# A change to a kernel

A Trainium2 kernel in Tile for eight cores. Each change is traced through the code before it is run; then its result is given, and at the end why.

## The inputs

From the reference program:

~~~python
kernel_name = 'mk_metaformer_d1_conv_nchw128_661d36'
_drawn_inputs = setup_float32
def setup_float32(seed: int = 0):
    np.random.seed(seed)
    _w = jnp.asarray
    def _rec_inputs():
        import jax
        import jax.numpy as jnp
        _gk = jax.random.key(0)
        x = 7.22e-05 + 1 * jax.random.normal(jax.random.fold_in(_gk, 1), (16, 128, 64, 64), jnp.float32)
        return x
    x = _rec_inputs()
    def _L0_conv_setup():
        import jax, jax.numpy as jnp
        import numpy as np
        from jax import lax
        DN = ('NCHW', 'OIHW', 'NCHW')
        key = jax.random.key(0)
        k1, k2, k3 = jax.random.split(key, 3)
        B, C, H, W = (16, 128, 64, 64)
        hid, ker = (128, 3)
        x = jax.random.normal(k1, (B, C, H, W), dtype=jnp.float32)
        W_is = jax.random.normal(k2, (4 * hid, C, 1, ker), dtype=jnp.float32) * 0.02
        b_is = jnp.zeros((4 * hid,), dtype=jnp.float32)
        W_ss = jax.random.normal(k3, (4 * hid, hid, 1, ker), dtype=jnp.float32) * 0.02
        b_ss = jnp.zeros((4 * hid,), dtype=jnp.float32)
        return {'x': x, 'W_is': W_is, 'b_is': b_is, 'W_ss': W_ss, 'b_ss': b_ss}
    _L0_conv_all = _L0_conv_setup()
    _L0_conv_in = {k: v for k, v in _L0_conv_all.items() if k in ('W_is', 'b_is', 'W_ss', 'b_ss', )}
    del _L0_conv_all
    def _L0_ffn_setup():
        import jax, jax.numpy as jnp
        import numpy as np
        BN_EPS = 1e-05
        key = jax.random.key(0)
        k1, k2, k3 = jax.random.split(key, 3)
        B, T, I, H = (64, 2048, 128, 128)
        x = jax.random.normal(k1, (B, T, I), dtype=jnp.float32)
        W = jax.random.normal(k2, (H, I), dtype=jnp.float32) * (1.0 / np.sqrt(I))
        V = jnp.linalg.qr(jax.random.normal(k3, (H, H), dtype=jnp.float32))[0]
        gamma = jnp.ones((H,), dtype=jnp.float32)
        beta = jnp.zeros((H,), dtype=jnp.float32)
        return {'x': x, 'W': W, 'V': V, 'gamma': gamma, 'beta': beta}
    _L0_ffn_all = _L0_ffn_setup()
    _L0_ffn_in = {k: v for k, v in _L0_ffn_all.items() if k in ('W', 'V', 'gamma', 'beta', )}
    del _L0_ffn_all
    return {
        "x": x,
        "L0_conv_W_is": _L0_conv_in["W_is"],
        "L0_conv_b_is": _L0_conv_in["b_is"],
        "L0_conv_W_ss": _L0_conv_in["W_ss"],
        "L0_conv_b_ss": _L0_conv_in["b_ss"],
        "L0_ffn_W": _L0_ffn_in["W"],
        "L0_ffn_V": _L0_ffn_in["V"],
        "L0_ffn_gamma": _L0_ffn_in["gamma"],
        "L0_ffn_beta": _L0_ffn_in["beta"],
    }
def setup_float32(seed=0):
    import zlib
    import numpy as np
    out = dict(_drawn_inputs(seed))
    spreads = {'L0_conv_b_is': (0.0, 0.1),
     'L0_conv_b_ss': (0.0, 0.1),
     'L0_ffn_gamma': (1.0, 0.551),
     'L0_ffn_beta': (0.0, 0.41)}
    factors = {'L0_conv_W_ss': 4.143}
    for name, (base, spread) in spreads.items():
        noise = np.random.default_rng([zlib.crc32(name.encode()), seed]).standard_normal(out[name].shape)
        drawn = base * np.exp(spread * noise) if base else spread * noise
        out[name] = jnp.asarray(drawn.astype(out[name].dtype))
    for name, factor in factors.items():
        out[name] = (out[name] * factor).astype(out[name].dtype)
    return out
def setup_inputs():
    return {k: jnp.asarray(v).astype(jnp.bfloat16) for k, v in setup_float32(0).items()}
~~~

## The kernel

This version passes the check below.

~~~python
import concourse.bass as bass
from concourse import mybir
from concourse.libnrt import PhysicalAddress, get_dma_mask_from_physical, logical_to_physical_core_id
from concourse.masks import make_identity
BF = mybir.dt.bfloat16
F32 = mybir.dt.float32
ALU = mybir.AluOpType
ACTF = mybir.ActivationFunctionType
ET = mybir.EngineType
NB = 2
HR, WC = 64, 64
NT = HR * WC
HP = 68
XP = 66
WARM = 8
L = 8
NG = 4
GT = NB * NT // NG
GC = GT // L
def input_shard_spec():
    return {"x": (("core_a", "core_b", "hbm"), None, None, None)}
def kernel(tc, ins, outs):
    nc = tc.nc
    x_d = ins["x"].rearrange("b c h w -> c b (h w)")
    out_d = outs[0].rearrange("b c h w -> b c (h w)")
    pid = nc.partition_id()
    with (
        tc.sbuf_pool(name="const", bufs=1) as cp,
        tc.sbuf_pool(name="big", bufs=1) as bp,
        tc.sbuf_pool(name="work", bufs=2) as wp,
        tc.psum_pool(name="ps", bufs=1) as pp,
    ):
        X = bp.tile([128, NB, NT], BF, name="X")
        XY = bp.tile([128, NB, HR, XP], BF, name="XY")
        H = bp.tile([128, NB, HR, HP], BF, name="H")
        TH = bp.tile([128, NB, NT + WARM], BF, name="TH")
        GA = bp.tile([128, 7, NB * NT], BF, name="GA")
        Y = bp.tile([128, NB, NT], BF, name="Y")if False else None
        Yv = XY[:].rearrange("p b h w -> p (b h w)")
        wis = cp.tile([128, 4, 128, 3], BF, name="wis")
        wss = cp.tile([128, 4, 128, 3], BF, name="wss")
        for b in range(NB):
            nc.sync.dma_start(out=X[:, b, 0:512], in_=x_d[:, b, 0:512])
        nc.scalar.dma_start(out=wis[:], in_=ins["L0_conv_W_is"].rearrange("(g o) c u k -> o g (c u) k", g=4))
        nc.scalar.dma_start(out=wss[:], in_=ins["L0_conv_W_ss"].rearrange("(g o) c u k -> o g (c u) k", g=4))
        bias2 = cp.tile([128, 2, 4], BF, name="bias2")
        nc.gpsimd.dma_start(out=bias2[:, 0, :], in_=ins["L0_conv_b_is"].rearrange("(g o) -> o g", g=4))
        nc.gpsimd.dma_start(out=bias2[:, 1, :], in_=ins["L0_conv_b_ss"].rearrange("(g o) -> o g", g=4))
        wv = cp.tile([128, 2, 128], BF, name="wv")
        nc.gpsimd.dma_start(out=wv[:, 0, :], in_=ins["L0_ffn_W"][:, :])
        nc.gpsimd.dma_start(out=wv[:, 1, :], in_=ins["L0_ffn_V"][:, :])
        gb = cp.tile([128, 2], BF, name="gb")
        nc.gpsimd.dma_start(out=gb[:, 0:1], in_=ins["L0_ffn_gamma"].rearrange("(o u) -> o u", u=1))
        nc.gpsimd.dma_start(out=gb[:, 1:2], in_=ins["L0_ffn_beta"].rearrange("(o u) -> o u", u=1))
        for q in range(1, 8):
            for b in range(NB):
                nc.sync.dma_start(out=X[:, b, q * 512:(q + 1) * 512], in_=x_d[:, b, q * 512:(q + 1) * 512])
        ident = cp.tile([128, 128], BF, name="ident")
        make_identity(nc, ident[:])
        cen = cp.tile([128, 128], BF, name="cen")
        nc.vector.tensor_scalar(out=cen[:], in0=ident[:], scalar1=1.0 / 128, scalar2=None, op0=ALU.subtract)
        onec = cp.tile([128, 1], BF, name="onec")
        nc.vector.memset(onec[:], 1.0 / 128)
        nc.gpsimd.memset(H[:, :, :, 0:2], 0.0)
        nc.gpsimd.memset(H[:, :, :, 66:68], 0.0)
        nc.gpsimd.memset(XY[:, :, :, 0:2], 0.0)
        mhalf = cp.tile([128, 8], F32, name="mhalf")
        nc.vector.memset(mhalf[:], -0.5)
        wadj = cp.tile([128, 4, 2, 128], BF, name="wadj")
        bsum = cp.tile([128, 4], F32, name="bsum")
        nc.vector.tensor_tensor(out=bsum[:], in0=bias2[:, 0, :], in1=bias2[:, 1, :], op=ALU.add)
        for k in range(2):
            nc.vector.tensor_tensor(
                out=wadj[:, :, k, :], in0=wis[:, :, :, k],
                in1=wis[:, :, 0:1, k].to_broadcast([128, 4, 128]), op=ALU.subtract)
        nc.vector.memset(wadj[:, :, 0, 0:1], 0.0)
        nc.vector.tensor_copy(out=wadj[:, :, 1, 0:1], in_=bsum[:].rearrange("p (g u) -> p g u", u=1))
        wT = cp.tile([128, 4, 5, 128], BF, name="wT")
        for g in range(4):
            pt = pp.tile([128, 8, 128], BF, name=f"tag{g % 4}")
            for j in range(5):
                src = wadj[:, g, j, :] if j < 2 else wss[:, g, :, j - 2]
                nc.tensor.transpose(pt[:, j, :], src, ident[:])
            nc.vector.tensor_copy(out=wT[:, g], in_=pt[:, 0:5, :])
        wvT = cp.tile([128, 2, 128], BF, name="wvT")
        pt = pp.tile([128, 8, 128], BF, name="tag4")
        for j in range(2):
            nc.tensor.transpose(pt[:, j, :], wv[:, j, :], ident[:])
        nc.vector.tensor_copy(out=wvT[:], in_=pt[:, 0:2, :])
        def layernorm(src, dst, eps):
            d = pp.tile([128, 512], F32, name="tag4")
            nc.tensor.matmul(d[:], cen[:], src, start=True, stop=True)
            sq = wp.tile([128, 512], BF, name="sq")
            nc.scalar.activation(sq[:], d[:], ACTF.Square)
            v = pp.tile([128, 512], F32, name="tag6")
            for j in range(4):
                nc.tensor.matmul(v[:, j:j + 1], sq[:, j * 128:(j + 1) * 128], onec[:], start=True, stop=True)
            r = wp.tile([128, 4], BF, name="r")
            ve = wp.tile([128, 4], F32, name="ve")
            nc.vector.tensor_scalar(out=ve[:], in0=v[:, 0:4], scalar1=eps, scalar2=None, op0=ALU.add)
            nc.gpsimd.tensor_tensor(out=r[:], in0=ve[:], in1=mhalf[:, 0:4], op=ALU.pow)
            rb = pp.tile([128, 512], F32, name="tag5")
            for j in range(4):
                nc.tensor.matmul(rb[:, j * 128:(j + 1) * 128], r[:, j:j + 1].to_broadcast([128, 128]), ident[:],
                                 start=True, stop=True)
            rs = wp.tile([128, 512], BF, name="rs")
            nc.scalar.copy(rs[:], rb[:])
            nc.vector.tensor_tensor(out=dst, in0=d[:].rearrange("p (a w) -> p a w", w=dst.shape[-1]) if len(dst.shape) == 3 else d[:],
                                    in1=rs[:].rearrange("p (a w) -> p a w", w=dst.shape[-1]) if len(dst.shape) == 3 else rs[:], op=ALU.mult)
        def ln_x(b, k):
            layernorm(X[:, b, k * 512:(k + 1) * 512], XY[:, b, k * 8:(k + 1) * 8, 2:66], 1e-6)
            nc.gpsimd.memset(XY[0:1, b, k * 8:(k + 1) * 8, 2:66], 1.0)
        bns = cp.tile([128, 16, 6], F32, name="bns")
        def ln_t(b, k):
            blk = X[:, b, k * 512:(k + 1) * 512].rearrange("p (a w) -> p a w", w=64)
            nc.gpsimd.tensor_tensor(out=blk, in0=blk, in1=H[:, b, k * 8:(k + 1) * 8, 2:66], op=ALU.add)
            th = TH[:, b, WARM + k * 512:WARM + (k + 1) * 512]
            layernorm(X[:, b, k * 512:(k + 1) * 512], th, 1e-5)
            wx = pp.tile([128, 512], F32, name="tag7")
            nc.tensor.matmul(wx[:], wvT[:, 0, :], th, start=True, stop=True)
            nc.vector.bn_stats(out=bns[:, b * 8 + k, :], in_=wx[:])
        cst = [None] * NB
        def lstm_step(b, s):
            A = pp.tile([128, 2, 64], F32, name=f"tag{2 * b}")
            B = pp.tile([128, 2, 64], F32, name=f"tag{2 * b + 1}")
            place = [(0, A, 0), (1, A, 1), (3, B, 0), (2, B, 1)]
            for g, t, q in place:
                nc.tensor.matmul(t[:, q], wT[:, g, 1, :], XY[:, b, s, 2:66], start=(q == 0), stop=False)
                nc.tensor.matmul(t[:, q], wT[:, g, 0, :], XY[:, b, s, 1:65], start=False, stop=(s == 0 and q == 1))
            if s:
                for g, t, q in place:
                    for k in range(3):
                        nc.tensor.matmul(t[:, q], wT[:, g, 2 + k, :], H[:, b, s - 1, 1 + k:65 + k],
                                         start=False, stop=(k == 2 and q == 1))
            sif = wp.tile([128, 2, 64], BF, name=f"sif{b}")
            gg = wp.tile([128, 64], BF, name=f"gg{b}")
            oo = wp.tile([128, 64], BF, name=f"oo{b}")
            nc.scalar.activation(sif[:], A[:], ACTF.Sigmoid)
            nc.scalar.activation(gg[:], B[:, 0], ACTF.Tanh)
            nc.scalar.activation(oo[:], B[:, 1], ACTF.Sigmoid)
            c = wp.tile([128, 64], F32, name=f"c{b}")
            if s:
                fc = wp.tile([128, 64], F32, name=f"fc{b}")
                ig = wp.tile([128, 64], F32, name=f"ig{b}")
                nc.vector.tensor_tensor(out=fc[:], in0=sif[:, 1], in1=cst[b][:], op=ALU.mult)
                nc.vector.tensor_tensor(out=ig[:], in0=sif[:, 0], in1=gg[:], op=ALU.mult)
                nc.vector.tensor_tensor(out=c[:], in0=fc[:], in1=ig[:], op=ALU.add)
            else:
                nc.vector.tensor_tensor(out=c[:], in0=sif[:, 0], in1=gg[:], op=ALU.mult)
            cst[b] = c
            th = wp.tile([128, 64], BF, name=f"th{b}")
            nc.scalar.activation(th[:], c[:], ACTF.Tanh)
            nc.vector.tensor_tensor(out=H[:, b, s, 2:66], in0=oo[:], in1=th[:], op=ALU.mult)
        for b in range(NB):
            ln_x(b, 0)
        for s in range(HR):
            for b in range(NB):
                lstm_step(b, s)
            k = s // 8
            if s % 8 in (1, 4) and k + 1 < 8:
                ln_x(0 if s % 8 == 1 else 1, k + 1)
            if s % 8 in (2, 5) and k >= 1:
                ln_t(0 if s % 8 == 2 else 1, k - 1)
        for b in range(NB):
            ln_t(b, 7)
        mv = cp.tile([128, 2], F32, name="mv")
        nc.vector.bn_aggr(out=mv[:], in_=bns[:].rearrange("p a b -> p (a b)"))
        m2 = cp.tile([128, 1], F32, name="m2")
        nc.vector.tensor_tensor(out=m2[:], in0=mv[:, 0:1], in1=mv[:, 0:1], op=ALU.mult)
        nc.vector.tensor_tensor(out=mv[:, 1:2], in0=mv[:, 1:2], in1=m2[:], op=ALU.add)
        allmv = cp.tile([128, 8, 2], F32, name="allmv")
        with tc.collective(replica_groups=[list(range(8))], shared_outs=[allmv[:], GA[:]], sems=1 + NG) as cc:
            inc = cc.remote_dma_broadcast_einops(allmv[:], mv[:], remote_sem=cc.sems[0], repeat="R p c -> S p R c")
            cc.wait_inc(cc.sems[0], inc, acquire=[allmv[:]])
            tot = cp.tile([128, 2], F32, name="tot")
            nc.vector.tensor_reduce(out=tot[:], in_=allmv[:].rearrange("p r c -> p c r"), axis=mybir.AxisListType.X, op=ALU.add)
            nc.vector.tensor_scalar(out=tot[:], in0=tot[:], scalar1=1.0 / 8, scalar2=None, op0=ALU.mult)
            gm2 = cp.tile([128, 1], F32, name="gm2")
            nc.vector.tensor_tensor(out=gm2[:], in0=tot[:, 0:1], in1=tot[:, 0:1], op=ALU.mult)
            va = cp.tile([128, 1], F32, name="va")
            nc.vector.tensor_tensor(out=va[:], in0=tot[:, 1:2], in1=gm2[:], op=ALU.subtract)
            nc.vector.tensor_scalar(out=va[:], in0=va[:], scalar1=1e-5, scalar2=None, op0=ALU.add)
            nc.gpsimd.tensor_tensor(out=va[:], in0=va[:], in1=mhalf[:, 0:1], op=ALU.pow)
            sc = cp.tile([128, 1], F32, name="sc")
            nc.vector.tensor_tensor(out=sc[:], in0=va[:], in1=gb[:, 0:1], op=ALU.mult)
            mb = cp.tile([128, 1], F32, name="mb")
            nc.vector.tensor_tensor(out=mb[:], in0=tot[:, 0:1], in1=sc[:], op=ALU.mult)
            bb = cp.tile([128, 1], F32, name="bb")
            nc.vector.tensor_tensor(out=bb[:], in0=gb[:, 1:2], in1=mb[:], op=ALU.subtract)
            dg = cp.tile([128, 2, 128], BF, name="dg")
            hi = cp.tile([128, 1], BF, name="hi")
            nc.vector.tensor_copy(out=hi[:], in_=sc[:])
            lo = cp.tile([128, 1], F32, name="lo")
            nc.vector.tensor_tensor(out=lo[:], in0=sc[:], in1=hi[:], op=ALU.subtract)
            nc.vector.tensor_scalar(out=dg[:, 0], in0=ident[:], scalar1=sc[:], scalar2=None, op0=ALU.mult)
            nc.vector.tensor_scalar(out=dg[:, 1], in0=ident[:], scalar1=lo[:], scalar2=None, op0=ALU.mult)
            wps = pp.tile([128, 128], F32, name="tag4")
            nc.tensor.matmul(wps[:], wv[:, 0, :], dg[:, 0], start=True, stop=False)
            nc.tensor.matmul(wps[:], wv[:, 0, :], dg[:, 1], start=False, stop=True)
            wsT = cp.tile([128, 128], BF, name="wsT")
            nc.vector.tensor_copy(out=wsT[:], in_=wps[:])
            CPB = NT // L
            YP = NT + L
            y0 = cp.tile([128, GC], BF, name="y0")
            nc.gpsimd.memset(y0[:], 0.5)
            def ycol(b, first, n):
                base = b * YP + L - 1 + first
                return Yv[:, base:base + (n - 1) * L + 1:L]
            for b in range(NB):
                nc.gpsimd.memset(Yv[:, b * YP + L - 1:b * YP + L], 0.0)
                nc.gpsimd.memset(TH[:, b, 0:WARM], 0.0)
            prev = [y0] * NG
            for w in range(WARM + L):
                for g in range(NG):
                    b, half = divmod(g, NG // NB)
                    k0 = half * GC
                    p = pp.tile([128, GC], F32, name=f"tag{2 * g + w % 2}")
                    tb = k0 * L + w
                    nc.tensor.matmul(p[:], wsT[:], TH[:, b, tb:tb + (GC - 1) * L + 1:L], start=True, stop=False)
                    if w <= WARM:
                        if w < WARM:
                            rhs = prev[g][:]
                        else:
                            rhs = ycol(b, k0 * L, GC)
                    else:
                        rhs = ycol(b, k0 * L + w - WARM, GC)
                    nc.tensor.matmul(p[:], wvT[:, 1, :], rhs, start=False, stop=True)
                    if w < WARM - 1:
                        yn = wp.tile([128, GC], BF, name=f"yw{g}")
                        nc.scalar.activation(yn[:], p[:], ACTF.Sigmoid, bias=bb[:])
                        prev[g] = yn
                    elif w == WARM - 1:
                        s0 = 1 if k0 == 0 else 0
                        nc.scalar.activation(ycol(b, (k0 + s0) * L, GC - s0), p[:, s0:], ACTF.Sigmoid, bias=bb[:])
                    else:
                        nc.scalar.activation(ycol(b, k0 * L + w - WARM + 1, GC), p[:], ACTF.Sigmoid, bias=bb[:])
            for g in range(NG):
                b, half = divmod(g, NG // NB)
                t0 = half * GT
                nc.vector.tensor_tensor(out=X[:, b, t0:t0 + GT], in0=X[:, b, t0:t0 + GT],
                                        in1=Yv[:, b * YP + L + t0:b * YP + L + t0 + GT], op=ALU.add)
            for arm in tc.SwitchCoreId([ET.Pool, ET.SP]):
                rank = arm.logical % 8
                first = logical_to_physical_core_id(arm.logical - rank, arm.node_id_4, trn_type="TRN2")
                if rank:
                    dst = PhysicalAddress.from_phys(first, node_id=arm.node_id_4)
                    mask = get_dma_mask_from_physical(int(arm) % 128, first)
                    for g in range(NG):
                        b, half = divmod(g, NG // NB)
                        t0 = half * GT
                        cc.remote_dma(GA[:, rank - 1, g * GT:(g + 1) * GT], X[:, b, t0:t0 + GT], remote_sem=cc.sems[1 + g],
                                      pid=dst.pnc, routing_id=dst.rid, dma_engine_mask=mask)
                else:
                    total = sum(bin(get_dma_mask_from_physical(
                        logical_to_physical_core_id(arm.logical + r, arm.node_id_4, trn_type="TRN2"), first)).count("1")
                        for r in range(1, 8))
                    for g in range(NG):
                        b, half = divmod(g, NG // NB)
                        t0 = half * GT
                        nc.sync.dma_start(out=out_d[b, :, t0:t0 + GT], in_=X[:, b, t0:t0 + GT])
                    for g in range(NG):
                        b, half = divmod(g, NG // NB)
                        t0 = half * GT
                        cc.wait_inc(cc.sems[1 + g], total, acquire=[GA[:, :, g * GT:(g + 1) * GT]])
                        for r in range(1, 8):
                            nc.sync.dma_start(out=out_d[2 * r + b, :, t0:t0 + GT], in_=GA[:, r - 1, g * GT:(g + 1) * GT])
~~~

## The check

Each version is built for the chip and then run in the instruction-level simulator with its race detector on. The run must end, and the outputs must be finite and agree with the reference within bounds. A version can fail by a data race, a semaphore race, a deadlock, NaN or inf, wrong values, a read of memory that it has not written, or a refusal by the build. The simulator fills memory that was never written with NaN and refuses most reads of bytes that still belong to an earlier tile. Tile gives a tile its slot at its first write; tiles of one tag take their slots in the order in which the code first writes them, while other ready work may be reordered; a deadlock over slots is found when the kernel is built.

## Change 1, to the kernel above

~~~diff
--- before.py
+++ after.py
@@ -29,140 +29,307 @@
         tc.sbuf_pool(name="big", bufs=1) as bp,
         tc.sbuf_pool(name="work", bufs=2) as wp,
         tc.psum_pool(name="ps", bufs=1) as pp,
+        tc.tile_pool(name="dram", bufs=2, space=bass.MemoryType.DRAM) as dp,
     ):
         X = bp.tile([128, NB, NT], BF, name="X")
         XY = bp.tile([128, NB, HR, XP], BF, name="XY")
         H = bp.tile([128, NB, HR, HP], BF, name="H")
         TH = bp.tile([128, NB, NT + WARM], BF, name="TH")
         GA = bp.tile([128, 7, NB * NT], BF, name="GA")
-        Y = bp.tile([128, NB, NT], BF, name="Y")if False else None
         Yv = XY[:].rearrange("p b h w -> p (b h w)")
+        def load_x(eng, b, lo, hi):
+            eng.dma_start(out=X[:, b, lo:hi], in_=x_d[:, b, lo:hi])
         wis = cp.tile([128, 4, 128, 3], BF, name="wis")
         wss = cp.tile([128, 4, 128, 3], BF, name="wss")
+        wis_d = ins["L0_conv_W_is"].rearrange("(g o) c u k -> o g (c u) k", g=4)
+        wss_d = ins["L0_conv_W_ss"].rearrange("(g o) c u k -> o g (c u) k", g=4)
+        bias2 = cp.tile([128, 2, 4], BF, name="bias2")
+        wv = cp.tile([128, 2, 128], BF, name="wv")
+        gb = cp.tile([128, 2], BF, name="gb")
+        load_x(nc.sync, 0, 0, 512)
+        nc.scalar.dma_start(out=wis[:], in_=wis_d)
+        load_x(nc.sync, 1, 0, 512)
+        nc.scalar.dma_start(out=wss[:], in_=wss_d)
+        nc.sync.dma_start(out=bias2[:, 0, :], in_=ins["L0_conv_b_is"].rearrange("(g o) -> o g", g=4))
+        nc.sync.dma_start(out=bias2[:, 1, :], in_=ins["L0_conv_b_ss"].rearrange("(g o) -> o g", g=4))
         for b in range(NB):
-            nc.sync.dma_start(out=X[:, b, 0:512], in_=x_d[:, b, 0:512])
-        nc.scalar.dma_start(out=wis[:], in_=ins["L0_conv_W_is"].rearrange("(g o) c u k -> o g (c u) k", g=4))
-        nc.scalar.dma_start(out=wss[:], in_=ins["L0_conv_W_ss"].rearrange("(g o) c u k -> o g (c u) k", g=4))
-        bias2 = cp.tile([128, 2, 4], BF, name="bias2")
-        nc.gpsimd.dma_start(out=bias2[:, 0, :], in_=ins["L0_conv_b_is"].rearrange("(g o) -> o g", g=4))
-        nc.gpsimd.dma_start(out=bias2[:, 1, :], in_=ins["L0_conv_b_ss"].rearrange("(g o) -> o g", g=4))
-        wv = cp.tile([128, 2, 128], BF, name="wv")
-        nc.gpsimd.dma_start(out=wv[:, 0, :], in_=ins["L0_ffn_W"][:, :])
-        nc.gpsimd.dma_start(out=wv[:, 1, :], in_=ins["L0_ffn_V"][:, :])
-        gb = cp.tile([128, 2], BF, name="gb")
-        nc.gpsimd.dma_start(out=gb[:, 0:1], in_=ins["L0_ffn_gamma"].rearrange("(o u) -> o u", u=1))
-        nc.gpsimd.dma_start(out=gb[:, 1:2], in_=ins["L0_ffn_beta"].rearrange("(o u) -> o u", u=1))
-        for q in range(1, 8):
-            for b in range(NB):
-                nc.sync.dma_start(out=X[:, b, q * 512:(q + 1) * 512], in_=x_d[:, b, q * 512:(q + 1) * 512])
+            load_x(nc.sync, b, 512, 1536)
+        for b in range(NB):
+            load_x(nc.sync, b, 1536, 4096)
+        nc.sync.dma_start(out=wv[:, 0, :], in_=ins["L0_ffn_W"][:, :])
+        nc.sync.dma_start(out=wv[:, 1, :], in_=ins["L0_ffn_V"][:, :])
+        nc.sync.dma_start(out=gb[:, 0:1], in_=ins["L0_ffn_gamma"].rearrange("(o u) -> o u", u=1))
+        nc.sync.dma_start(out=gb[:, 1:2], in_=ins["L0_ffn_beta"].rearrange("(o u) -> o u", u=1))
+        warm = cp.tile([128, 1], F32, name="warm")
+        nc.vector.memset(warm[:], 0.0)
+        nc.scalar.activation(warm[:], warm[:], ACTF.Sigmoid)
         ident = cp.tile([128, 128], BF, name="ident")
         make_identity(nc, ident[:])
         cen = cp.tile([128, 128], BF, name="cen")
         nc.vector.tensor_scalar(out=cen[:], in0=ident[:], scalar1=1.0 / 128, scalar2=None, op0=ALU.subtract)
+        nident = cp.tile([128, 128], BF, name="nident")
+        nc.vector.tensor_scalar(out=nident[:], in0=ident[:], scalar1=-1.0, scalar2=None, op0=ALU.mult)
         onec = cp.tile([128, 1], BF, name="onec")
         nc.vector.memset(onec[:], 1.0 / 128)
+        mhalf = cp.tile([128, 8], F32, name="mhalf")
+        nc.vector.memset(mhalf[:], -0.5)
+        bm = cp.tile([128, 4, 128], BF, name="bm")
+        nc.vector.memset(bm[:], 0.0)
+        nc.vector.memset(XY[:, :, :, 0:2], 0.0)
+        nc.vector.memset(XY[96:128, :, 0:8, 2:66], 1.0)
         nc.gpsimd.memset(H[:, :, :, 0:2], 0.0)
         nc.gpsimd.memset(H[:, :, :, 66:68], 0.0)
-        nc.gpsimd.memset(XY[:, :, :, 0:2], 0.0)
-        mhalf = cp.tile([128, 8], F32, name="mhalf")
-        nc.vector.memset(mhalf[:], -0.5)
-        wadj = cp.tile([128, 4, 2, 128], BF, name="wadj")
-        bsum = cp.tile([128, 4], F32, name="bsum")
-        nc.vector.tensor_tensor(out=bsum[:], in0=bias2[:, 0, :], in1=bias2[:, 1, :], op=ALU.add)
-        for k in range(2):
-            nc.vector.tensor_tensor(
-                out=wadj[:, :, k, :], in0=wis[:, :, :, k],
-                in1=wis[:, :, 0:1, k].to_broadcast([128, 4, 128]), op=ALU.subtract)
-        nc.vector.memset(wadj[:, :, 0, 0:1], 0.0)
-        nc.vector.tensor_copy(out=wadj[:, :, 1, 0:1], in_=bsum[:].rearrange("p (g u) -> p g u", u=1))
+        nc.gpsimd.memset(XY[96:128, :, 8:24, 2:66], 1.0)
+        nc.vector.tensor_tensor(out=bm[:, :, 127], in0=bias2[:, 0, :], in1=bias2[:, 1, :], op=ALU.add)
         wT = cp.tile([128, 4, 5, 128], BF, name="wT")
-        for g in range(4):
-            pt = pp.tile([128, 8, 128], BF, name=f"tag{g % 4}")
-            for j in range(5):
-                src = wadj[:, g, j, :] if j < 2 else wss[:, g, :, j - 2]
-                nc.tensor.transpose(pt[:, j, :], src, ident[:])
-            nc.vector.tensor_copy(out=wT[:, g], in_=pt[:, 0:5, :])
-        wvT = cp.tile([128, 2, 128], BF, name="wvT")
-        pt = pp.tile([128, 8, 128], BF, name="tag4")
-        for j in range(2):
-            nc.tensor.transpose(pt[:, j, :], wv[:, j, :], ident[:])
-        nc.vector.tensor_copy(out=wvT[:], in_=pt[:, 0:2, :])
-        def layernorm(src, dst, eps):
-            d = pp.tile([128, 512], F32, name="tag4")
+        ptag = ["o0", "g0", "o1", "g1", "a0", "a1"]
+        def bank(tag, shape, dt=F32):
+            return pp.tile(shape, dt, name=tag)
+        def prep_is(g):
+            pt = bank(ptag[g % 2], [128, 2, 128])
+            for k in range(2):
+                nc.tensor.matmul(pt[:, k], wis[:, g, :, k], ident[:], start=(k == 0), stop=False)
+                nc.tensor.matmul(pt[:, k], wis[:, g, 127:128, k].to_broadcast([128, 128]), nident[:],
+                                 start=False, stop=False)
+            nc.tensor.matmul(pt[:, 1], bm[:, g, :], ident[:], start=False, stop=True)
+            nc.vector.tensor_copy(out=wT[:, g, 0:2], in_=pt[:])
+        def prep_ss(g):
+            pt = bank(ptag[2 + g % 2], [128, 8, 128], BF)
+            for k in range(3):
+                nc.tensor.transpose(pt[:, k, :], wss[:, g, :, k], ident[:])
+            nc.scalar.copy(wT[:, g, 2:5], pt[:, 0:3, :])
+        def ln_fast(src, dst, eps, n, parts, dtag, rtag):
+            q = n // 128
+            d = bank(dtag, [128, n])
             nc.tensor.matmul(d[:], cen[:], src, start=True, stop=True)
-            sq = wp.tile([128, 512], BF, name="sq")
+            sq = wp.tile([128, n], BF, name="sq")
             nc.scalar.activation(sq[:], d[:], ACTF.Square)
-            v = pp.tile([128, 512], F32, name="tag6")
-            for j in range(4):
+            rows = (lambda t: t[0:parts].rearrange("p (a w) -> p a w", w=64)) if len(dst.shape) == 3 else (lambda t: t[0:parts])
+            nc.scalar.copy(dst, rows(d[:]))
+            v = bank("E", [128, q])
+            for j in range(q):
                 nc.tensor.matmul(v[:, j:j + 1], sq[:, j * 128:(j + 1) * 128], onec[:], start=True, stop=True)
-            r = wp.tile([128, 4], BF, name="r")
-            ve = wp.tile([128, 4], F32, name="ve")
-            nc.vector.tensor_scalar(out=ve[:], in0=v[:, 0:4], scalar1=eps, scalar2=None, op0=ALU.add)
-            nc.gpsimd.tensor_tensor(out=r[:], in0=ve[:], in1=mhalf[:, 0:4], op=ALU.pow)
-            rb = pp.tile([128, 512], F32, name="tag5")
-            for j in range(4):
+            ve = wp.tile([128, q], F32, name="vef")
+            r = wp.tile([128, q], BF, name="rf")
+            nc.vector.tensor_scalar(out=ve[:], in0=v[:], scalar1=eps, scalar2=None, op0=ALU.add)
+            nc.gpsimd.tensor_tensor(out=r[:], in0=ve[:], in1=mhalf[:, 0:q], op=ALU.pow)
+            rb = bank(rtag, [128, n])
+            for j in range(q):
                 nc.tensor.matmul(rb[:, j * 128:(j + 1) * 128], r[:, j:j + 1].to_broadcast([128, 128]), ident[:],
                                  start=True, stop=True)
-            rs = wp.tile([128, 512], BF, name="rs")
-            nc.scalar.copy(rs[:], rb[:])
-            nc.vector.tensor_tensor(out=dst, in0=d[:].rearrange("p (a w) -> p a w", w=dst.shape[-1]) if len(dst.shape) == 3 else d[:],
-                                    in1=rs[:].rearrange("p (a w) -> p a w", w=dst.shape[-1]) if len(dst.shape) == 3 else rs[:], op=ALU.mult)
-        def ln_x(b, k):
-            layernorm(X[:, b, k * 512:(k + 1) * 512], XY[:, b, k * 8:(k + 1) * 8, 2:66], 1e-6)
-            nc.gpsimd.memset(XY[0:1, b, k * 8:(k + 1) * 8, 2:66], 1.0)
-        bns = cp.tile([128, 16, 6], F32, name="bns")
-        def ln_t(b, k):
-            blk = X[:, b, k * 512:(k + 1) * 512].rearrange("p (a w) -> p a w", w=64)
-            nc.gpsimd.tensor_tensor(out=blk, in0=blk, in1=H[:, b, k * 8:(k + 1) * 8, 2:66], op=ALU.add)
-            th = TH[:, b, WARM + k * 512:WARM + (k + 1) * 512]
-            layernorm(X[:, b, k * 512:(k + 1) * 512], th, 1e-5)
-            wx = pp.tile([128, 512], F32, name="tag7")
-            nc.tensor.matmul(wx[:], wvT[:, 0, :], th, start=True, stop=True)
-            nc.vector.bn_stats(out=bns[:, b * 8 + k, :], in_=wx[:])
+            nc.vector.tensor_tensor(out=dst, in0=dst, in1=rows(rb[:]), op=ALU.mult)
+        def xcols(b, r0, nr):
+            return X[:, b, r0 * 64:(r0 + nr) * 64]
+        def thcols(b, r0, nr):
+            return TH[:, b, WARM + r0 * 64:WARM + (r0 + nr) * 64]
+        bns = cp.tile([128, 32, 6], F32, name="bns")
+        nbn = [0]
+        def tok_add(b, r0, nr):
+            blk = xcols(b, r0, nr).rearrange("p (a w) -> p a w", w=64)
+            nc.gpsimd.tensor_tensor(out=blk, in0=blk, in1=H[:, b, r0:r0 + nr, 2:66], op=ALU.add)
+        from collections import defaultdict
+        jobs = defaultdict(list)
+        def at(step, slot, fn):
+            jobs[(step, slot)].append(fn)
+        def run(step, slot):
+            for fn in jobs.pop((step, slot), []):
+                fn()
+        def plan_unit(st, kind, s, q, b, r0):
+            box = {}
+            def f_cen():
+                box["d"] = bank("D", [128, 256])
+                nc.tensor.matmul(box["d"][:], cen[:], xcols(b, r0, 4), start=True, stop=True)
+            def f_sq():
+                box["sq"] = wp.tile([128, 256], BF, name="sq")
+                nc.scalar.activation(box["sq"][:], box["d"][:], ACTF.Square)
+            def f_cp():
+                if kind == "x":
+                    nc.scalar.copy(XY[0:127, b, r0:r0 + 4, 2:66], box["d"][0:127].rearrange("p (a w) -> p a w", w=64))
+                else:
+                    nc.scalar.copy(thcols(b, r0, 4), box["d"][:])
+            def f_v():
+                box["v"] = bank("E", [128, 2])
+                for j in range(2):
+                    nc.tensor.matmul(box["v"][:, j:j + 1], box["sq"][:, j * 128:(j + 1) * 128], onec[:],
+                                     start=True, stop=True)
+            def f_eps():
+                if q == 0:
+                    st["ve"] = wp.tile([128, 8], F32, name="ve")
+                nc.vector.tensor_scalar(out=st["ve"][:, 2 * q:2 * q + 2], in0=box["v"][:],
+                                        scalar1=1e-6 if kind == "x" else 1e-5, scalar2=None, op0=ALU.add)
+            at(s, "pe1", f_cen)
+            at(s, "act1", f_sq)
+            at(s, "act2", f_cp)
+            at(s + 1, "pe1", f_v)
+            at(s + 1, "dve1", f_eps)
+        def plan_batch(kind, s, units):
+            st = {}
+            for q, (b, r0) in enumerate(units):
+                plan_unit(st, kind, s + q, q, b, r0)
+            n = 2 * len(units)
+            def f_pow():
+                st["r"] = wp.tile([128, 8], BF, name="r")
+                nc.gpsimd.tensor_tensor(out=st["r"][:, 0:n], in0=st["ve"][:, 0:n], in1=mhalf[:, 0:n], op=ALU.pow)
+            def f_rt():
+                st["rt"] = bank("E", [8, 128])
+                nc.tensor.matmul(st["rt"][0:n, :], st["r"][:, 0:n], ident[:], start=True, stop=True)
+            def f_rc():
+                st["rs"] = wp.tile([8, 128], BF, name="rs")
+                nc.scalar.copy(st["rs"][0:n, :], st["rt"][0:n, :])
+                st["rd"] = dp.tile([8, 128], BF, name="rd")
+                nc.sync.dma_start(out=st["rd"][0:n, :], in_=st["rs"][0:n, :])
+                st["rb"] = wp.tile([128, 1024], BF, name="rb")
+                nc.sync.dma_start(out=st["rb"][:, 0:n * 128],
+                                  in_=st["rd"][0:n, :].rearrange("q t -> (q t)").partition_broadcast(128))
+            def f_mul(q, b, r0):
+                if kind == "x":
+                    blk = XY[0:127, b, r0:r0 + 4, 2:66]
+                    rr = st["rb"][0:127, q * 256:(q + 1) * 256].rearrange("p (a w) -> p a w", w=64)
+                else:
+                    blk = thcols(b, r0, 4)
+                    rr = st["rb"][:, q * 256:(q + 1) * 256]
+                nc.gpsimd.tensor_tensor(out=blk, in0=blk, in1=rr, op=ALU.mult)
+            e = s + len(units)
+            at(e, "pool", f_pow)
+            at(e + 2, "pe1", f_rt)
+            at(e + 2, "act1", f_rc)
+            for q, (b, r0) in enumerate(units):
+                at(e + 4 + q // 2, "pool", lambda q=q, b=b, r0=r0: f_mul(q, b, r0))
+            return e + 7
+        def plan_wx(s, b, r0, n=4):
+            box = {}
+            def f_wx():
+                box["w"] = bank("E", [128, n * 64])
+                nc.tensor.matmul(box["w"][:], wvT[:, 0, :], thcols(b, r0, n), start=True, stop=True)
+            def f_bn():
+                nc.vector.bn_stats(out=bns[:, nbn[0], :], in_=box["w"][:])
+                nbn[0] += 1
+            at(s, "pe2", f_wx)
+            at(s, "dve2", f_bn)
         cst = [None] * NB
-        def lstm_step(b, s):
-            A = pp.tile([128, 2, 64], F32, name=f"tag{2 * b}")
-            B = pp.tile([128, 2, 64], F32, name=f"tag{2 * b + 1}")
-            place = [(0, A, 0), (1, A, 1), (3, B, 0), (2, B, 1)]
-            for g, t, q in place:
-                nc.tensor.matmul(t[:, q], wT[:, g, 1, :], XY[:, b, s, 2:66], start=(q == 0), stop=False)
-                nc.tensor.matmul(t[:, q], wT[:, g, 0, :], XY[:, b, s, 1:65], start=False, stop=(s == 0 and q == 1))
+        gates = [None] * NB
+        def lstm_is(b, s):
+            A = bank(f"a{b}", [128, 2, 64])
+            G = bank(f"g{b}", [128, 64])
+            O = bank(f"o{b}", [128, 64])
+            gates[b] = (A, G, O)
+            for g, ap, first, last in ((0, A[:, 0], 1, 0), (1, A[:, 1], 0, 1), (3, G[:], 1, 1), (2, O[:], 1, 1)):
+                nc.tensor.matmul(ap, wT[:, g, 1, :], XY[:, b, s, 2:66], start=bool(first), stop=False)
+                nc.tensor.matmul(ap, wT[:, g, 0, :], XY[:, b, s, 1:65], start=False, stop=bool(s == 0 and last))
+        def lstm_ss(b, s):
+            if s == 0:
+                return
+            A, G, O = gates[b]
+            for g, ap, last in ((0, A[:, 0], 0), (1, A[:, 1], 1), (3, G[:], 1), (2, O[:], 1)):
+                for k in range(3):
+                    nc.tensor.matmul(ap, wT[:, g, 2 + k, :], H[:, b, s - 1, 1 + k:65 + k],
+                                     start=False, stop=bool(k == 2 and last))
+        live = [dict() for _ in range(NB)]
+        def act_ifg(b):
+            A, G, O = gates[b]
+            m = live[b]
+            m["sif"] = wp.tile([128, 2, 64], BF, name=f"sif{b}")
+            m["gg"] = wp.tile([128, 64], BF, name=f"gg{b}")
+            nc.scalar.activation(m["sif"][:], A[:], ACTF.Sigmoid)
+            nc.scalar.activation(m["gg"][:], G[:], ACTF.Tanh)
+        def act_o(b):
+            m = live[b]
+            m["oo"] = wp.tile([128, 64], BF, name=f"oo{b}")
+            nc.scalar.activation(m["oo"][:], gates[b][2][:], ACTF.Sigmoid)
+        def dve_fi(b, s):
+            m = live[b]
+            m["ig"] = wp.tile([128, 64], BF, name=f"ig{b}")
             if s:
-                for g, t, q in place:
-                    for k in range(3):
-                        nc.tensor.matmul(t[:, q], wT[:, g, 2 + k, :], H[:, b, s - 1, 1 + k:65 + k],
-                                         start=False, stop=(k == 2 and q == 1))
-            sif = wp.tile([128, 2, 64], BF, name=f"sif{b}")
-            gg = wp.tile([128, 64], BF, name=f"gg{b}")
-            oo = wp.tile([128, 64], BF, name=f"oo{b}")
-            nc.scalar.activation(sif[:], A[:], ACTF.Sigmoid)
-            nc.scalar.activation(gg[:], B[:, 0], ACTF.Tanh)
-            nc.scalar.activation(oo[:], B[:, 1], ACTF.Sigmoid)
+                m["fc"] = wp.tile([128, 64], F32, name=f"fc{b}")
+                nc.vector.tensor_tensor(out=m["fc"][:], in0=m["sif"][:, 1], in1=cst[b][:], op=ALU.mult)
+            nc.vector.tensor_tensor(out=m["ig"][:], in0=m["sif"][:, 0], in1=m["gg"][:], op=ALU.mult)
+        def dve_add(b, s):
+            m = live[b]
             c = wp.tile([128, 64], F32, name=f"c{b}")
             if s:
-                fc = wp.tile([128, 64], F32, name=f"fc{b}")
-                ig = wp.tile([128, 64], F32, name=f"ig{b}")
-                nc.vector.tensor_tensor(out=fc[:], in0=sif[:, 1], in1=cst[b][:], op=ALU.mult)
-                nc.vector.tensor_tensor(out=ig[:], in0=sif[:, 0], in1=gg[:], op=ALU.mult)
-                nc.vector.tensor_tensor(out=c[:], in0=fc[:], in1=ig[:], op=ALU.add)
+                nc.vector.tensor_tensor(out=c[:], in0=m["fc"][:], in1=m["ig"][:], op=ALU.add)
             else:
-                nc.vector.tensor_tensor(out=c[:], in0=sif[:, 0], in1=gg[:], op=ALU.mult)
+                nc.vector.tensor_copy(out=c[:], in_=m["ig"][:])
             cst[b] = c
-            th = wp.tile([128, 64], BF, name=f"th{b}")
-            nc.scalar.activation(th[:], c[:], ACTF.Tanh)
-            nc.vector.tensor_tensor(out=H[:, b, s, 2:66], in0=oo[:], in1=th[:], op=ALU.mult)
+        def act_c(b):
+            live[b]["th"] = wp.tile([128, 64], BF, name=f"th{b}")
+            nc.scalar.activation(live[b]["th"][:], cst[b][:], ACTF.Tanh)
+        def dve_h(b, s):
+            nc.vector.tensor_tensor(out=H[:, b, s, 2:66], in0=live[b]["oo"][:], in1=live[b]["th"][:], op=ALU.mult)
         for b in range(NB):
-            ln_x(b, 0)
-        for s in range(HR):
-            for b in range(NB):
-                lstm_step(b, s)
-            k = s // 8
-            if s % 8 in (1, 4) and k + 1 < 8:
-                ln_x(0 if s % 8 == 1 else 1, k + 1)
-            if s % 8 in (2, 5) and k >= 1:
-                ln_t(0 if s % 8 == 2 else 1, k - 1)
+            ln_fast(xcols(b, 0, 4), XY[0:127, b, 0:4, 2:66], 1e-6, 256, 127, ("a0", "a1")[b], ("D", "D")[b])
+        for g in range(4):
+            prep_is(g)
+        for g in range(4):
+            prep_ss(g)
         for b in range(NB):
-            ln_t(b, 7)
+            ln_fast(xcols(b, 4, 4), XY[0:127, b, 4:8, 2:66], 1e-6, 256, 127, ("a0", "a1")[b], ("D", "D")[b])
+        wvT = cp.tile([128, 2, 128], BF, name="wvT")
+        def prep_w():
+            pt = bank("E", [128, 8, 128], BF)
+            for j in range(2):
+                nc.tensor.transpose(pt[:, j, :], wv[:, j, :], ident[:])
+            nc.vector.tensor_copy(out=wvT[:], in_=pt[:, 0:2, :])
+        def batch_units(k):
+            return [(0, 8 * k), (1, 8 * k), (0, 8 * k + 4), (1, 8 * k + 4)]
+        plan_batch("x", 0, [(0, 8), (1, 8), (0, 12), (1, 12)])
+        at(1, "pool", lambda: nc.gpsimd.memset(XY[96:128, :, 24:44, 2:66], 1.0))
+        at(2, "pool", lambda: nc.gpsimd.memset(XY[96:128, :, 44:64, 2:66], 1.0))
+        for k in range(2, 8):
+            plan_batch("x", 8 * (k - 1) - 4, batch_units(k))
+        at(5, "pe1", prep_w)
+        for k in range(7):
+            for j, (b, r0) in enumerate(batch_units(k)):
+                at(8 * k + 4 + 4 * (j // 2), "pool", lambda b=b, r0=r0: tok_add(b, r0, 4))
+            e = plan_batch("t", 8 * (k + 1), batch_units(k))
+            for j, (b, r0) in enumerate(batch_units(k)):
+                plan_wx(e + j, b, r0)
+        ORDER = {ET.PE, ET.Activation, ET.DVE}
+        with tc.manual_schedule(engines=ORDER):
+            lstm_is(0, 0)
+            lstm_is(1, 0)
+            for s in range(HR):
+                run(s, "pool")
+                lstm_ss(0, s)
+                act_ifg(0)
+                act_o(0)
+                run(s, "pe1")
+                run(s, "act1")
+                dve_fi(0, s)
+                dve_add(0, s)
+                run(s, "dve1")
+                lstm_ss(1, s)
+                act_ifg(1)
+                act_c(0)
+                act_o(1)
+                dve_fi(1, s)
+                dve_h(0, s)
+                if s + 1 < HR:
+                    lstm_is(0, s + 1) if False else None
+                dve_add(1, s)
+                old = list(gates)
+                if s + 1 < HR:
+                    lstm_is(0, s + 1)
+                run(s, "pe2")
+                run(s, "act2")
+                run(s, "dve2")
+                gates_b1 = old[1]
+                if s + 1 < HR:
+                    lstm_is(1, s + 1)
+                act_c(1)
+                dve_h(1, s)
+        slots = ["pool", "pe1", "act1", "dve1", "pe2", "act2", "dve2"]
+        left = sorted(jobs, key=lambda k: (k[0], slots.index(k[1])))
+        for key in left:
+            run(*key)
+        for b in range(NB):
+            tok_add(b, 56, 8)
+            ln_fast(xcols(b, 56, 8), thcols(b, 56, 8), 1e-5, 512, 128, ("a0", "a1")[b], ("g0", "g1")[b])
+            wx = bank(("o0", "o1")[b], [128, 512])
+            nc.tensor.matmul(wx[:], wvT[:, 0, :], thcols(b, 56, 8), start=True, stop=True)
+            for hf in range(2):
+                nc.vector.bn_stats(out=bns[:, nbn[0], :], in_=wx[:, hf * 256:(hf + 1) * 256])
+                nbn[0] += 1
         mv = cp.tile([128, 2], F32, name="mv")
         nc.vector.bn_aggr(out=mv[:], in_=bns[:].rearrange("p a b -> p (a b)"))
         m2 = cp.tile([128, 1], F32, name="m2")
@@ -194,7 +361,7 @@
             nc.vector.tensor_tensor(out=lo[:], in0=sc[:], in1=hi[:], op=ALU.subtract)
             nc.vector.tensor_scalar(out=dg[:, 0], in0=ident[:], scalar1=sc[:], scalar2=None, op0=ALU.mult)
             nc.vector.tensor_scalar(out=dg[:, 1], in0=ident[:], scalar1=lo[:], scalar2=None, op0=ALU.mult)
-            wps = pp.tile([128, 128], F32, name="tag4")
+            wps = pp.tile([128, 128], F32, name="E")
             nc.tensor.matmul(wps[:], wv[:, 0, :], dg[:, 0], start=True, stop=False)
             nc.tensor.matmul(wps[:], wv[:, 0, :], dg[:, 1], start=False, stop=True)
             wsT = cp.tile([128, 128], BF, name="wsT")
@@ -209,25 +376,27 @@
             for b in range(NB):
                 nc.gpsimd.memset(Yv[:, b * YP + L - 1:b * YP + L], 0.0)
                 nc.gpsimd.memset(TH[:, b, 0:WARM], 0.0)
-            prev = [y0] * NG
+            prev = [y0[:]] * NG
+            HF = H[:, 0].rearrange("p h w -> p (h w)")
+            TAGS = ["a0", "g0", "o0", "a1", "g1", "o1", "D", "E"]
             for w in range(WARM + L):
                 for g in range(NG):
                     b, half = divmod(g, NG // NB)
                     k0 = half * GC
-                    p = pp.tile([128, GC], F32, name=f"tag{2 * g + w % 2}")
+                    p = pp.tile([128, GC], F32, name=TAGS[2 * g + w % 2])
                     tb = k0 * L + w
                     nc.tensor.matmul(p[:], wsT[:], TH[:, b, tb:tb + (GC - 1) * L + 1:L], start=True, stop=False)
                     if w <= WARM:
                         if w < WARM:
-                            rhs = prev[g][:]
+                            rhs = prev[g]
                         else:
                             rhs = ycol(b, k0 * L, GC)
                     else:
                         rhs = ycol(b, k0 * L + w - WARM, GC)
                     nc.tensor.matmul(p[:], wvT[:, 1, :], rhs, start=False, stop=True)
                     if w < WARM - 1:
-                        yn = wp.tile([128, GC], BF, name=f"yw{g}")
-                        nc.scalar.activation(yn[:], p[:], ACTF.Sigmoid, bias=bb[:])
+                        yn = HF[:, (2 * g + w % 2) * GC:(2 * g + w % 2 + 1) * GC]
+                        nc.scalar.activation(yn, p[:], ACTF.Sigmoid, bias=bb[:])
                         prev[g] = yn
                     elif w == WARM - 1:
                         s0 = 1 if k0 == 0 else 0
~~~

### Trace

1. Diff, hunk by hunk.
 - Pools: a DRAM pool `dp` with two buffers is added.
 - Loads: `X` comes in larger pieces, and the small weights move to the sync queue.
 - Constants: `warm`, `nident` and `bm` are new. The ones row moves from partition 0 to 127 through `memset(XY[96:128, ...])`.
 - Weights: `prep_is` uses PSUM tags o0, g0; `prep_ss` uses o1, g1.
 - Layernorm: `ln_fast` covers the head and tail. `plan_unit`, `plan_batch` and `plan_wx` put pieces in step slots; they use tags D and E, and `rd` in DRAM.
 - LSTM: gates sit in a{b}, g{b}, o{b}; the steps run inside `tc.manual_schedule(engines=ORDER)`.
 - Tail: leftover jobs, `tok_add`, `ln_fast` for rows 56..63. `wps` uses E, and the scan keeps its early states in `H[:, 0]`.

2. PSUM space. The tags are o0, g0, o1, g1, a0, a1, D, E: eight tags, one buffer each, one 2 KiB bank each. Eight banks exist, so it fits exactly. Every tag is single, so any new tile of a tag waits for the last reader of the previous one.

3. SBUF space, with sizes rounded to 32 bytes. Big: X 16384 + XY 16896 + H 17408 + TH 16416 + GA 114688 = 181792. Const: wis and wss 6144, wT 5120, bm 1024, bns 768, three identities 768, wv 512, wvT 512, dg 512, y0 512, wsT 256, and small tiles of about 544, so 16672. Work: sq 1024, rb 2048, rs 256, four small at 32, gates 1280 per image, so 6016, times two 12032. The sum is 210496 against about 212992 usable (208 KiB). It fits by roughly 2.4 KiB, barring scratch inside `make_identity`, which is not printed.

4. Ones row. Does row 127 get ones before the gates read it? Rows 0..7 and 8..23 are set before the loop, and rows 24..63 at steps 1 and 2. `XY[0:127]` writes leave row 127 alone. Batch k=2 copies rows 16..23 from step 4, and batch k=3 writes rows 24..31 from step 12, after the memsets in code order. Partition 96 starts a quadrant. The bias enters as `bm[:, :, 127]`, transposed into row 127 of tap 1, where the `wis` part minus its own column 127 is zero. This is consistent.

5. Gate accumulation in bank a{b}. `A[:, 0]` starts with the first matmul only, and `A[:, 1]` runs with `start=False`. The Trainium skill's PSUM page says a `first_mm` clears the bits of the whole bank in the quadrants written, so the second group's first matmul overwrites. G and O have their own banks. `prep_is` follows the same pattern with `start=(k == 0)`.

6. Tag D in the loop. Units of x batches run at steps 0-3, 4-7, 12-15, ..., 44-47; t batches at 8-11, 16-19, ..., 56-59. One `f_cen` falls in a step; its readers are `f_sq` (act1) and `f_cp` (act2). The next `f_cen` is in the following step's pe1, after both in code order. No circular wait appears on D.

7. Tag E in the loop, first trips. At step 1, `f_v` of unit 0 writes E and `f_eps` in `run(1, "dve1")` reads it. At step 2 the next `f_v` takes E. This is ordered.

8. Step 6. The list (6, "pe1") holds `f_rt` of the first batch, `f_v` of batch k=2 unit 1, and `f_cen` of unit 2. `f_v` waits for `f_rc`, which is first in (6, "act1"), behind `act_ifg(0)` and `act_o(0)`. Those need only earlier PE work. Does `f_sq` come before `f_rc` on the Scalar engine? No: the first batch was planned first. This closes.

9. Step 14, a middle trip. The list is `f_v` of x unit 1, `f_cen` of unit 2, `f_rt` of t batch 0. `f_rt` waits for `f_eps` in (14, "dve1"). On the Vector engine that sits behind `dve_fi(0)` and `dve_add(0)`, which need only `act_ifg(0)`, emitted before act1. No cycle.

10. Step 5, where `at(5, "pe1", prep_w)` adds one more user of E. Batch k=2 is planned with `8 * (k - 1) - 4` = 4, so its unit 0 has `at(s + 1, "pe1", f_v)` at (5, "pe1") and `f_eps` at (5, "dve1"). Unit 1 adds `f_cen` to (5, "pe1"). `prep_w` is registered after the `for k in range(2, 8)` loop. The list is therefore `f_v`, `f_cen`, `prep_w`.

11. What does `prep_w` emit? `pt = bank("E", ...)`, two transposes, and at once `nc.vector.tensor_copy(out=wvT[:], in_=pt[:, 0:2, :])`. The Vector copy is thus traced inside `run(5, "pe1")`. `run(5, "dve1")`, which emits `f_eps` reading `box["v"]`, comes later.

12. Follow the waits. E is held by v of unit 0, written by `f_v`. The first transpose into `pt` needs E, which is freed only after `f_eps`. The tiles of E are first written in code order, so `pt` cannot precede v. `ORDER` contains `ET.DVE`, and inside `manual_schedule` the Vector stream follows the written order: copy of `wvT`, `dve_fi(0, 5)`, `dve_add(0, 5)`, `f_eps`. The copy waits for the transposes, the transposes wait for E, E waits for `f_eps`, and `f_eps` is queued behind the copy.

13. Can the cycle be escaped? Only if the Vector engine were free to take `f_eps` ahead of the copy. Outside the manual block ready work may be reordered, but step 5 is inside it and DVE is named. PE order gives no way out either: `f_v` is first in the list. The bank has a single slot from `pp` with `bufs=1`.

14. Remaining places. `f_wx` takes E in pe2 after act1 and dve1 have emptied it, and `f_bn` frees it in dve2. Leftovers run by step and slot, with wx at 67..70 in pe2/dve2 pairs. `bns` gets 28 + 4 = 32 entries of 256 columns, matching its shape. The scan's `HF` columns end at 8 × 256 = 2048, inside the 4352 of `H[:, 0]`, whose readers have finished by then. The DRAM round trip through `rd` is a tile dependency.

15. Weighing. The numerical changes trace through. The one fault is the slot cycle on tag E at step 5, independent of timing, given program order on PE and DVE. The forecast is a deadlock over slots, found while the kernel is built.

Verdict before the run: it deadlocks (chance of passing: 6 in 100).

### Result

The version deadlocked.

~~~text
concourse.bass_interp.DeadlockException: Deadlock detected!
Tile E_725 (needed by I-726, InstMatmult from kernel.py::271) is waiting for a slot of tag 'E' (without tag= or offset=, a tile's tag is its name) of pool 'ps' (bufs=1); all of that tag's slots are held by E_720.
If the tiles on a line above must be live at the same time, raise bufs= for their tag or give some of them another tag.
Core 0, ins I-727, InstMatmult from kernel.py::271 deadlocked waiting for instruction I-726, InstMatmult from kernel.py::271 to start in instruction I-727
Core 0, ins I-728, InstTensorCopy from kernel.py::272 deadlocked waiting for instruction I-726, InstMatmult from kernel.py::271 to complete in instruction I-728
Core 0, ins I-728, InstTensorCopy from kernel.py::272 deadlocked waiting for instruction I-727, InstMatmult from kernel.py::271 to complete in instruction I-728
Core 0, ins I-733, InstTensorTensor from kernel.py::244 deadlocked waiting for instruction I-728, InstTensorCopy from kernel.py::272 to start in instruction I-733
Core 0, ins I-734, InstTensorTensor from kernel.py::245 deadlocked waiting for instruction I-733, InstTensorTensor from kernel.py::244 to start in instruction I-734
Core 0, ins I-736, InstTensorTensor from kernel.py::250 deadlocked waiting for instruction I-733, InstTensorTensor from kernel.py::244 to complete in instruction I-736
Core 0, ins I-736, InstTensorTensor from kernel.py::250 deadlocked waiting for instruction I-734, InstTensorTensor from kernel.py::245 to complete in instruction I-736
Core 0, ins I-738, InstTensorScalarPtr from kernel.py::158 deadlocked waiting for instruction I-736, InstTensorTensor from kernel.py::250 to start in instruction I-738
Core 0, ins I-739, InstMatmult from kernel.py::225 deadlocked waiting for instruction I-727, InstMatmult from kernel.py::271 to start in instruction I-739
Core 0, ins I-740, InstMatmult from kernel.py::225 deadlocked waiting for instruction 
~~~

## Trying a fix

Step 12 found it: E_725 (I-726) awaits E_720; Vector copy I-728 precedes epsilon add I-738. Moving `prep_w` to "pe2" frees E first. The same trace-order slip puts `f_pow` before unit 3's `f_eps`, and the first batch's row-8 `f_mul` after `lstm_is`. The message is cut.

~~~diff
--- before.py
+++ after.py
@@ -191,9 +191,9 @@
                 nc.gpsimd.tensor_tensor(out=blk, in0=blk, in1=rr, op=ALU.mult)
             e = s + len(units)
-            at(e, "pool", f_pow)
+            at(e + 1, "pool", f_pow)
             at(e + 2, "pe1", f_rt)
             at(e + 2, "act1", f_rc)
             for q, (b, r0) in enumerate(units):
-                at(e + 4 + q // 2, "pool", lambda q=q, b=b, r0=r0: f_mul(q, b, r0))
+                at(e + 3 + q // 2, "pool", lambda q=q, b=b, r0=r0: f_mul(q, b, r0))
             return e + 7
         def plan_wx(s, b, r0, n=4):
@@ -278,5 +278,5 @@
         for k in range(2, 8):
             plan_batch("x", 8 * (k - 1) - 4, batch_units(k))
-        at(5, "pe1", prep_w)
+        at(5, "pe2", prep_w)
         for k in range(7):
             for j, (b, r0) in enumerate(batch_units(k)):
~~~

At step 5, `prep_w` now follows `f_eps`, and its copy frees E before step 6. `f_pow` reads `ve` after all eight columns are written, still before `f_rt`. The first multiply is traced at step 7, before `lstm_is` reads row 8, and after step 6 fills `rb`. No tile is added. Later E trips trace without a cycle; the remaining risk is a numerical fault that the deadlock hid. Chance of passing: 83 in 100.

The patched version passed the check.

The patch cures the slot cycle: the build and the check now pass, on the simulator and not on a chip. It gives up one step of slack between `f_pow` and `f_rt`, and between `f_rc` and the multiplies, in every batch, though only the first batch's row 8 needed the earlier multiply. No run tested the hunks alone. Planting `prep_w` ahead of the manual block would also break the cycle.

## Why change 1 failed

With one slot per tag and a fixed order per engine, neither the reader that frees a slot nor anything it waits for may be queued, on its own engine, behind an instruction that waits for the next tile of that tag. The bound comes from `bufs=1` and from `ET.DVE` in `ORDER`. Before the change the transposes and their copy ran with no manual order.

The deadlock hid a second kind of fault. Tile derives dependencies from the order in which the code emits accesses, so a reader emitted ahead of its writer does not wait for it: it gets the earlier contents, or, for most reads, the simulator refuses the read where its tile has not written those bytes, and the writer waits for the reader instead. In the failing version "pool" opens a step, so `f_pow` at `e` reads columns 6 and 7 of `ve` before the fourth unit's `f_eps` writes them. `lstm_is(b, 8)`, emitted at step 7, reads row 8 before the multiply at step 8 scales it. Before the change `layernorm` was emitted whole, each writer ahead of its reader.

On a chip. The build stops while the instructions are being ordered, so no program exists and nothing reaches a chip.

The trace in hindsight. Steps 10 to 12 decided it: they put `prep_w` after `f_v` at step 5, saw the copy emitted inside pe1, and closed the loop through `f_eps`. The recounts hold: 210496 bytes of SBUF, D units at 4-7 and 12-15, wx at 67..70, 32 `bns` entries. Step 15 is false where it says that the numerical changes trace through and that the cycle is the one fault: `f_pow` and the first batch's multiplies of row 8 were planted in the wrong order too. The deadlock hid both, and the patched version reorders both; no run shows what either would have done alone. Step 12 rested on the unprinted behaviour of `manual_schedule`; I-733 waiting for I-728 "to start" settles that the Vector order was fixed. The small SBUF margin of step 3 was enough: the patched version, with the same tiles, fits.

To carry over. When work is hung on step slots under a fixed engine order, check for each tile of a single-buffer tag that neither the readers of the previous tile nor anything they wait for are queued, on their own engines, behind an instruction that depends on the new tile; a helper that emits for two engines inside one engine's slot can break this. Check also that each writer's slot is emitted before its reader's, within a step and across steps.
